# A change to a kernel

A Trainium2 kernel in Tile for eight cores. Each change is traced through the code before it is run; then its result is given, and at the end why.

## The inputs

From the reference program:

~~~python
kernel_name = 'mk_conv_attn_hybrid_d2_conv_nchw512_r2_1d8b85'
~~~

The reference program's inputs, by name, type and shape, before any split over the cores:

~~~text
x: bfloat16 [8, 256, 32, 32]
L0_conv_gn_w: bfloat16 [256]
L0_conv_gn_b: bfloat16 [256]
L0_conv_w_qkv: bfloat16 [768, 256]
L0_conv_b_qkv: bfloat16 [768]
L0_conv_w_proj: bfloat16 [256, 256]
L0_conv_b_proj: bfloat16 [256]
L1_attn_Wqk: bfloat16 [256, 512]
L1_attn_bqk: bfloat16 [512]
L1_attn_lepe_w: bfloat16 [256, 1, 3]
L1_attn_lepe_b: bfloat16 [256]
L1_ffn_fc1_w: bfloat16 [1024, 256]
L1_ffn_fc1_b: bfloat16 [1024]
L1_ffn_fc2_w: bfloat16 [128, 1024]
L1_ffn_fc2_b: bfloat16 [128]
~~~

## The kernel

This version passes the check below. Lines that stand in the diff are not repeated here, as marked.

~~~python
import math
import numpy as np
import ml_dtypes
from concourse import mybir
from concourse.libnrt import (
    TRN2_NUM_CORES_PER_NODE,
    PhysicalAddress,
    get_dma_mask_from_physical,
    logical_to_physical_core_id,
)
BF = mybir.dt.bfloat16
F32 = mybir.dt.float32
# ... lines 13 to 19 stand in the diff
    p = np.arange(128)
    parts = {}
    parts["ident"] = np.eye(128)
    parts["gn"] = (p[:, None] // 8 == p[None, :] // 8) / 8.0
    c = np.eye(256) - 1.0 / 256
    parts["cen"] = np.concatenate([c[:128], c[128:]], axis=1)
    n, m = 128, 256
    pos = np.linspace(0.0, 1.0, m, dtype=np.float32) * np.float32(n - 1)
    i0 = np.clip(np.floor(pos).astype(np.int32), 0, n - 2)
    w = pos - i0
    g = np.zeros((m, m))
    ch = np.arange(m)
    for cp in range(m):
        g[cp, ch // 2 == i0[cp]] += 0.5 * (1 - w[cp])
        g[cp, ch // 2 == i0[cp] + 1] += 0.5 * w[cp]
    parts["g"] = np.concatenate([g[:128], g[128:]], axis=1)
    parts["e"] = 0.5 * (ch[None, :] // 2 == p[:, None])
    parts["pair"] = -0.25 * (p[:, None] // 2 == p[None, :] // 2)
    parts["mask"] = 1.0 * (p[:, None] // 32 == p[None, :] // 32)
    rot = np.zeros((128, 128))
    for d in range(128):
        if d % 32 < 16:
            rot[d, d + 16] = -1.0
        else:
            rot[d, d - 16] = 1.0
    parts["rot"] = rot
    parts["rott"] = rot.T
    inv = 1.0 / 10000.0 ** (np.arange(0, 32, 2) / 32.0)
    t = np.arange(1024)
    ang = t[:, None] * inv[None, :]
    parts["cosc"] = np.cos(ang).T[p % 16]
    parts["sinc"] = np.sin(ang).T[p % 16]
    parts["cost"] = np.cos(ang).reshape(8, 128, 16).transpose(1, 0, 2).reshape(128, 128)
    parts["sint"] = np.sin(ang).reshape(8, 128, 16).transpose(1, 0, 2).reshape(128, 128)
    off = 0
    cols = {}
    for k, v in parts.items():
        cols[k] = (off, v.shape[1])
        off += v.shape[1]
    arr = np.concatenate([v.astype(np.float32) for v in parts.values()], axis=1)
    return np.ascontiguousarray(arr.astype(ml_dtypes.bfloat16)), cols
def kernel(tc, ins, outs):
    nc = tc.nc
    out = outs[0]
    arr, cols = _consts()
    cdram = nc.inline_tensor(arr, name="hyb_consts")
    scale = 1.0 / math.sqrt(32.0)
    with (
        tc.sbuf_pool(name="const", bufs=1) as cp,
        tc.sbuf_pool(name="big", bufs=1) as bp,
        tc.sbuf_pool(name="work", bufs=2) as wp,
        tc.psum_pool(name="ps", bufs=1) as pp,
    ):
        def ps(nm, tag="s"):
            return pp.tile([128, 1024], F32, name=nm, tag=tag, bufs=3 if tag == "s" else 1)
        res = bp.tile([128, 2, 2, 512], BF, name="res")
# ... lines 76 to 97 stand in the diff
        bv = cp.tile([128, 256], BF, name="bv")
        nc.vector.memset(bv[:], 0.0)
        nc.gpsimd.dma_start(
# ... lines 101 to 191 stand in the diff
                for h in range(2):
# ... lines 193 to 289 stand in the diff
            for m in range(2):
                mm(pv[:, 0:512], lhsT=onem[:], rhs=sq[:, m * 512:(m + 1) * 512], start=(m == 0), stop=(m == 1))
            rs = wp.tile([128, 512], F32, name="rs")
            nc.scalar.activation(out=rs[:], in_=pv[:, 0:512], func=ACT.Ln, bias=epsc[:, 0:1])
# ... lines 294 to 326 stand in the diff
                tok = 1 + n * 512 + t * 128
                o = pk[:, t * 256:(t + 1) * 256]
                for k in range(2):
                    mm(o, lhsT=y1[:, k, tok:tok + 128], rhs=wqk[:, k, 256:512], start=(k == 0), stop=False)
# ... lines 331 to 345 stand in the diff
        mask = C("mask")
        pkv = ps("pkv", "a")
        for m in range(2):
            ms = slice(m * 128, (m + 1) * 128)
            for i, (l, rr) in enumerate(((kt, None), (kc, vv), (ks, vv))):
                o = pkv[:, m * 512 + i * 128:m * 512 + (i + 1) * 128]
                for t in range(8):
                    mm(o, lhsT=l[:, t, ms], rhs=onek[:] if rr is None else rr[:, t, ms], start=(t == 0), stop=(t == 7))
            nc.vector.tensor_mul(out=bd[:, m, :], in0=pkv[:, m * 512:m * 512 + 128], in1=mask)
            for i in range(2):
                nc.vector.scalar_tensor_tensor(out=ab[:, m, i, :], in0=pkv[:, m * 512 + (1 + i) * 128:m * 512 + (2 + i) * 128], scalar=1.0 / 1024, in1=mask, op0=ALU.mult, op1=ALU.mult)
        pm = ps("pm")
        for m in range(2):
            o = pm[:, m * 512:m * 512 + 128]
            mm(o, lhsT=ident, rhs=ab[:, m, 0, :], start=True, stop=False)
            mm(o, lhsT=C("rott"), rhs=ab[:, m, 1, :], start=False, stop=True)
            o = pm[:, m * 512 + 128:m * 512 + 256]
# ... lines 363 to 368 stand in the diff
        for n in range(2):
# ... lines 370 to 414 stand in the diff
                mm(o, lhsT=C("pair"), rhs=sp[:, m, ns], start=True, stop=False)
                for b in range(8):
                    mm(o, lhsT=w2e[:, b, m * 128:(m + 1) * 128], rhs=hg[:, b, :], start=False, stop=(b == 7))
                nc.vector.scalar_tensor_tensor(
                    out=res[:, n, m, :].rearrange("p (i two) -> p i two", two=2),
                    in0=o.unsqueeze(2).to_broadcast([128, 256, 2]),
                    scalar=fb[:, m:m + 1],
                    in1=w2[:, m, H[n]].rearrange("p (i two) -> p i two", two=2),
                    op0=ALU.add, op1=ALU.add,
                )
        ov = out.rearrange("r (m p) h w -> p r m (h w)", p=128)
        with tc.collective(replica_groups=[list(range(8))], shared_outs=[obuf[:]], sems=2) as cc:
            for arm in tc.SwitchCoreId([mybir.EngineType.Pool, mybir.EngineType.SP], n=TRN2_NUM_CORES_PER_NODE):
                me = arm.logical % 8
                node = arm.node_id_4
                root = logical_to_physical_core_id(arm.logical - me, node)
                pa = PhysicalAddress.from_phys(root, node_id=node)
                mask_ = get_dma_mask_from_physical(arm.pa.phys, root)
                if not me:
                    cc.wait_entry_barrier(synchronizes=[obuf[:]])
                for n in range(2):
                    if me:
                        cc.remote_dma(
                            obuf[:, n, me].rearrange("p m c -> p (m c)"),
                            res[:, n].rearrange("p m c -> p (m c)"),
                            remote_sem=cc.sems[n], pid=pa.pnc, routing_id=pa.rid, dma_engine_mask=mask_,
                        )
                    else:
                        nc.sync.dma_start(out=ov[:, 0, :, H[n]], in_=res[:, n])
                        inc = 0
                        for r in range(1, 8):
                            sp_ = logical_to_physical_core_id(arm.logical + r, node)
                            inc += bin(get_dma_mask_from_physical(sp_, root)).count("1")
                        cc.wait_inc(cc.sems[n], inc, acquire=[obuf[:, n]])
                        for r in range(1, 8):
                            nc.sync.dma_start(out=ov[:, r, :, H[n]], in_=obuf[:, n, r])
~~~

## The check

Each version is built for the chip and then run in the instruction-level simulator with its race detector on. The run must end, and the outputs must be finite and agree with the reference within bounds. A version can fail by a data race, a semaphore race, a deadlock, NaN or inf, wrong values, a read of memory that it has not written, or a refusal by the build. The simulator fills memory that was never written with NaN and refuses most reads of bytes that still belong to an earlier tile. Tile gives a tile its slot at its first write; tiles of one tag take their slots in the order in which the code first writes them, while other ready work may be reordered; a deadlock over slots is found when the kernel is built. The race detector takes semaphore waits and drains, with what follows from them, as order. Queue order serves between TensorE's matmuls and transposes, except in the row-tile case below; on another engine it does not order a compute instruction's write after an earlier compute instruction's read, whatever the distance. It also counts as data races, when nothing orders them, two engines on one PSUM bank and 32-partition quadrant, reads included; two matmuls from different row tiles of one tiling mode into one bank and quadrant; and two Pool instructions in which different Q7 cores both read or both write the same 16 partitions, the cores being counted from each operand's start partition. A wait on an engine's compute instruction covers its earlier compute instructions. Most reads of SBUF or PSUM bytes last written under another tensor's name are refused, padding included.

## Change 1, to the kernel above

~~~diff
--- before.py
+++ after.py
@@ -13,7 +13,7 @@
 ACT = mybir.ActivationFunctionType
 ALU = mybir.AluOpType
 AX = mybir.AxisListType
-_CONST_COLS = {}
+NWARM = 12
 def input_shard_spec():
     return {"x": (("core_a", "core_b", "hbm"), None, None, None)}
 def _consts():
@@ -76,22 +76,20 @@
         obuf = bp.tile([128, 2, 8, 2, 512], BF, name="obuf")
         xs = bp.tile([128, 2, 1024], BF, name="xs", tag="sh_xs")
         xin = ins["x"][0].rearrange("(m p) h w -> p m (h w)", p=128)
-        nc.sync.dma_start(out=xs[:, 0, :], in_=xin[:, 0, :])
-        nc.scalar.dma_start(out=xs[:, 1, :], in_=xin[:, 1, :])
         cst = cp.tile([128, arr.shape[1]], BF, name="cst")
-        early = cols["cen"][0]
-        nc.gpsimd.dma_start(out=cst[:, :early], in_=cdram[:, :early])
         wq = bp.tile([128, 6, 256], BF, name="wq")
-        nc.sync.dma_start(out=wq[:], in_=ins["L0_conv_w_qkv"].rearrange("(b p) c -> p b c", p=128))
-        def C(name, a=0, b=None):
-            o, n = cols[name]
-            return cst[:, o + a:o + (n if b is None else b)]
         st = cp.tile([16, 128], BF, name="st")
         two = lambda k: ins[k].rearrange("(a b) -> a b", b=128)
         bqkv = ins["L0_conv_b_qkv"].rearrange("(g h w) -> g h w", g=2, w=96)
         st3 = st[:].rearrange("r (h w) -> r h w", w=32)
+        early = cols["cen"][0]
+        nc.sync.dma_start(out=xs[:, 0, :], in_=xin[:, 0, :])
+        nc.scalar.dma_start(out=xs[:, 1, :], in_=xin[:, 1, :])
+        nc.sync.dma_start(out=cst[:, :early], in_=cdram[:, :early])
         nc.scalar.dma_start(out=st[0:2, :], in_=two("L0_conv_gn_w"))
+        nc.sync.dma_start(out=wq[:], in_=ins["L0_conv_w_qkv"].rearrange("(b p) c -> p b c", p=128))
         nc.scalar.dma_start(out=st[2:4, :], in_=two("L0_conv_gn_b"))
+        nc.scalar.preload_act_table_set("natural_log_exp_and_others")
         for g in range(2):
             nc.gpsimd.dma_start(out=st3[4 + g:5 + g], in_=bqkv[g:g + 1, :, 0:32])
             nc.gpsimd.dma_start(out=st3[6 + g:7 + g], in_=bqkv[g:g + 1, :, 32:64])
@@ -101,91 +99,86 @@
             out=bv[0:1, :].rearrange("p (h w) -> p h w", w=32),
             in_=ins["L0_conv_b_qkv"].rearrange("(o h w) -> o h w", o=1, w=96)[:, :, 64:96],
         )
-        nc.scalar.dma_start(out=st[8:10, :], in_=two("L0_conv_b_proj"))
-        nc.scalar.dma_start(out=st[10:12, :], in_=two("L1_attn_lepe_b"))
-        nc.scalar.dma_start(out=st[12:13, :], in_=two("L1_ffn_fc2_b"))
-        lw = cp.tile([2, 384], BF, name="lw")
-        nc.scalar.dma_start(out=lw[:], in_=ins["L1_attn_lepe_w"].rearrange("(a b) o k -> a (b o k)", a=2))
-        wpj = bp.tile([128, 2, 256], BF, name="wpj")
-        nc.sync.dma_start(out=wpj[:], in_=ins["L0_conv_w_proj"].rearrange("(b p) c -> p b c", p=128))
-        nc.sync.dma_start(out=cst[:, early:], in_=cdram[:, early:])
-        wqk = bp.tile([128, 2, 512], BF, name="wqk")
-        nc.sync.dma_start(out=wqk[:], in_=ins["L1_attn_Wqk"].rearrange("(b p) c -> p b c", p=128))
-        f1 = bp.tile([128, 8, 256], BF, name="f1", tag="sh_f1")
-        nc.sync.dma_start(out=f1[:], in_=ins["L1_ffn_fc1_w"].rearrange("(b p) c -> p b c", p=128))
-        f2 = bp.tile([128, 1024], BF, name="f2")
-        nc.sync.dma_start(out=f2[:], in_=ins["L1_ffn_fc2_w"][:, :])
-        bk = cp.tile([128, 512], BF, name="bk")
-        nc.vector.memset(bk[:], 0.0)
-        nc.scalar.dma_start(out=bk[0:1, :], in_=ins["L1_attn_bqk"].rearrange("(o c) -> o c", o=1))
-        f1b = cp.tile([128, 1024], BF, name="f1b")
-        nc.vector.memset(f1b[:], 0.0)
-        nc.scalar.dma_start(out=f1b[0:1, :], in_=ins["L1_ffn_fc1_b"].rearrange("(o c) -> o c", o=1))
-        nc.scalar.preload_act_table_set("natural_log_exp_and_others")
+        nc.sync.dma_start(out=st[8:10, :], in_=two("L0_conv_b_proj"))
+        nc.sync.dma_start(out=st[10:12, :], in_=two("L1_attn_lepe_b"))
+        nc.sync.dma_start(out=st[12:13, :], in_=two("L1_ffn_fc2_b"))
         ones = cp.tile([128, 512], BF, name="ones")
         nc.vector.memset(ones[:], 1.0)
         onem = cp.tile([128, 128], BF, name="onem")
         nc.vector.memset(onem[:], 1.0 / 256)
         onek = cp.tile([128, 128], BF, name="onek")
         nc.vector.memset(onek[:], 1.0 / 1024)
+        epsc = cp.tile([128, 3], F32, name="epsc")
+        nc.vector.memset(epsc[:, 0:2], 1e-5)
+        nc.vector.memset(epsc[:, 2:3], 1e-6)
+        bk = cp.tile([128, 512], BF, name="bk")
+        nc.vector.memset(bk[:], 0.0)
+        def C(name, a=0, b=None):
+            o, n = cols[name]
+            return cst[:, o + a:o + (n if b is None else b)]
         ident = C("ident")
         mm = nc.tensor.matmul
-        colp = ps("colp")
-        mm(colp[:, 0:13], lhsT=st[0:13, :], rhs=ident[0:13, 0:13], start=True, stop=True)
-        lw3 = lw[:].rearrange("a (b k) -> a b k", k=3)
-        for j in range(3):
-            mm(colp[:, 13 + 2 * j:15 + 2 * j], lhsT=lw3[:, :, j], rhs=ident[0:2, 0:2], start=True, stop=True)
-        col = cp.tile([128, 24], F32, name="col")
-        nc.vector.tensor_copy(out=col[:, 0:19], in_=colp[:, 0:19])
-        wT = bp.tile([128, 2, 3, 256], BF, name="wT")
-        for k in range(2):
-            wtp = ps("wtp")
-            for b in range(6):
-                mm(wtp[:, b * 128:(b + 1) * 128], lhsT=wq[:, b, k * 128:(k + 1) * 128], rhs=ident, start=True, stop=True)
-            src = wtp[:, 0:768].rearrange("p (h j w) -> p h j w", j=3, w=32)
-            for j in range(3):
-                dst = wT[:, k, j, :].rearrange("p (h w) -> p h w", w=32)
-                if j == 2:
-                    nc.scalar.copy(out=dst, in_=src[:, :, j, :])
-                else:
-                    nc.vector.tensor_copy(out=dst, in_=src[:, :, j, :])
+        warm = ps("warm")
+        for i in range(NWARM):
+            mm(warm[:, 0:512], lhsT=ones[:, 0:128], rhs=ones[:], start=True, stop=True)
         s6 = wp.tile([128, 2, 2, 6], F32, name="s6", bufs=1)
         mv = wp.tile([128, 2, 2], F32, name="mv", bufs=1)
-        s4 = wp.tile([128, 2, 2], F32, name="s4", bufs=1)
         gnf = cp.tile([128, 128], F32, name="gnf")
         nc.gpsimd.tensor_copy(out=gnf[:], in_=C("gn"))
         for m in range(2):
             for h in range(2):
                 nc.vector.bn_stats(out=s6[:, m, h, :], in_=xs[:, m, h * 512:(h + 1) * 512])
             nc.vector.bn_aggr(out=mv[:, m, :], in_=s6[:, m, :, :].rearrange("p a b -> p (a b)"))
-        nc.vector.tensor_copy(out=s4[:, 0, :], in_=mv[:, :, 0])
-        nc.vector.tensor_mul(out=s4[:, 1, :], in0=mv[:, :, 0], in1=mv[:, :, 0])
-        nc.vector.tensor_add(out=s4[:, 1, :], in0=s4[:, 1, :], in1=mv[:, :, 1])
+            nc.vector.scalar_tensor_tensor(out=mv[:, m, 1:2], in0=mv[:, m, 0:1], scalar=mv[:, m, 0:1], in1=mv[:, m, 1:2], op0=ALU.mult, op1=ALU.add)
         gp = ps("gp")
-        mm(gp[:, 0:4], lhsT=gnf[:], rhs=s4[:].rearrange("p a b -> p (a b)"), start=True, stop=True)
-        gs = wp.tile([128, 4], F32, name="gs", bufs=1)
-        nc.vector.tensor_copy(out=gs[:], in_=gp[:, 0:4])
+        mm(gp[:, 0:4], lhsT=gnf[:], rhs=mv[:].rearrange("p a b -> p (a b)"), start=True, stop=True)
+        gs = wp.tile([128, 2, 2], F32, name="gs", bufs=1)
+        nc.vector.tensor_copy(out=gs[:].rearrange("p a b -> p (a b)"), in_=gp[:, 0:4])
         gv = wp.tile([128, 2], F32, name="gv", bufs=1)
-        nc.vector.tensor_mul(out=gv[:], in0=gs[:, 0:2], in1=gs[:, 0:2])
-        nc.vector.tensor_sub(out=gv[:], in0=gs[:, 2:4], in1=gv[:])
-        epsc = cp.tile([128, 3], F32, name="epsc")
-        nc.vector.memset(epsc[:, 0:2], 1e-5)
-        nc.vector.memset(epsc[:, 2:3], 1e-6)
+        nc.vector.tensor_mul(out=gv[:], in0=gs[:, :, 0], in1=gs[:, :, 0])
+        nc.vector.tensor_sub(out=gv[:], in0=gs[:, :, 1], in1=gv[:])
         nc.scalar.activation(out=gv[:], in_=gv[:], func=ACT.Ln, bias=epsc[:, 0:1])
         nc.scalar.activation(out=gv[:], in_=gv[:], func=ACT.Exp, scale=-0.5)
+        col = cp.tile([128, 24], F32, name="col")
+        colp = ps("colp")
+        mm(colp[:, 0:13], lhsT=st[0:13, :], rhs=ident[0:13, 0:13], start=True, stop=True)
+        nc.vector.tensor_copy(out=col[:, 0:13], in_=colp[:, 0:13])
+        wT = bp.tile([128, 2, 3, 256], BF, name="wT")
+        for k in range(2):
+            wtp = ps("wtp")
+            for b in range(6):
+                mm(wtp[:, b * 128:(b + 1) * 128], lhsT=wq[:, b, k * 128:(k + 1) * 128], rhs=ident, start=True, stop=True)
+            src = wtp[:, 0:768].rearrange("p (h j w) -> p j h w", j=3, w=32)
+            nc.scalar.copy(out=wT[:, k].rearrange("p j (h w) -> p j h w", w=32), in_=src)
         gA = wp.tile([128, 2], F32, name="gA", bufs=1)
         gB = wp.tile([128, 2], F32, name="gB", bufs=1)
         nc.vector.tensor_mul(out=gA[:], in0=gv[:], in1=col[:, 0:2])
-        nc.vector.tensor_mul(out=gB[:], in0=gs[:, 0:2], in1=gA[:])
+        nc.vector.tensor_mul(out=gB[:], in0=gs[:, :, 0], in1=gA[:])
         nc.vector.tensor_sub(out=gB[:], in0=col[:, 2:4], in1=gB[:])
         xn = bp.tile([128, 2, 1024], BF, name="xn", tag="sh_xn")
         for m in range(2):
             nc.vector.tensor_scalar(out=xn[:, m, :], in0=xs[:, m, :], scalar1=gA[:, m:m + 1], scalar2=gB[:, m:m + 1], op0=ALU.mult, op1=ALU.add)
+        wpj = bp.tile([128, 2, 256], BF, name="wpj")
+        wqk = bp.tile([128, 2, 512], BF, name="wqk")
+        f1 = bp.tile([128, 8, 256], BF, name="f1", tag="sh_f1")
+        f2 = bp.tile([128, 1024], BF, name="f2")
+        lw = cp.tile([2, 384], BF, name="lw")
+        st2 = cp.tile([8, 128], BF, name="st2")
+        nc.sync.dma_start(out=cst[:, early:], in_=cdram[:, early:])
+        nc.sync.dma_start(out=wpj[:], in_=ins["L0_conv_w_proj"].rearrange("(b p) c -> p b c", p=128))
+        nc.sync.dma_start(out=f1[:], in_=ins["L1_ffn_fc1_w"].rearrange("(b p) c -> p b c", p=128))
+        nc.sync.dma_start(out=f2[:], in_=ins["L1_ffn_fc2_w"][:, :])
+        nc.sync.dma_start(out=lw[:], in_=ins["L1_attn_lepe_w"].rearrange("(a b) o k -> a (b o k)", a=2))
+        nc.sync.dma_start(out=st2[:], in_=two("L1_ffn_fc1_b"))
+        nc.sync.dma_start(out=bk[0:1, :], in_=ins["L1_attn_bqk"].rearrange("(o c) -> o c", o=1))
+        nc.sync.dma_start(out=wqk[:], in_=ins["L1_attn_Wqk"].rearrange("(b p) c -> p b c", p=128))
         xb = bp.tile([128, 2, 1024], BF, name="xb")
-        for m in range(2):
-            nc.gpsimd.tensor_scalar(out=xb[:, m, :], in0=xs[:, m, :], scalar1=col[:, 8 + m:9 + m], scalar2=1.0, op0=ALU.add, op1=ALU.mult)
-        qk = bp.tile([128, 2, 2, 1024], BF, name="qk")
-        vt = bp.tile([128, 8, 256], BF, name="vt")
+        xbl = bp.tile([128, 2, 1024], BF, name="xbl")
+        qk = bp.tile([128, 2, 2, 1024], BF, name="qk", tag="sh_qk")
+        kf = bp.tile([128, 2, 1024], BF, name="kf", tag="sh_kf")
+        vt = bp.tile([128, 8, 256], BF, name="vt", tag="sh_vt")
+        fac = cp.tile([128, 2], F32, name="fac")
+        flag = cp.tile([128, 2], F32, name="flag")
         def proj_qk(g):
             for j in range(2):
                 p = ps("pqk")
@@ -193,97 +186,189 @@
                     for k in range(2):
                         mm(p[:, h * 512:(h + 1) * 512], lhsT=wT[:, k, j, g * 128:(g + 1) * 128], rhs=xn[:, k, h * 512:(h + 1) * 512], start=(k == 0), stop=(k == 1))
                 bias = col[:, 4 + 2 * j + g:5 + 2 * j + g]
-                if j == 0:
-                    nc.vector.tensor_scalar(out=qk[:, j, g, :], in0=p[:], scalar1=bias, scalar2=scale, op0=ALU.add, op1=ALU.mult)
+                if j == 0 or g == 1:
+                    nc.vector.tensor_scalar(out=qk[:, j, g, :], in0=p[:], scalar1=bias, scalar2=scale if j == 0 else 1.0, op0=ALU.add, op1=ALU.mult)
                 else:
                     nc.scalar.activation(out=qk[:, j, g, :], in_=p[:], func=ACT.Identity, bias=bias)
+        def proj_v():
+            for tt in range(2):
+                p = ps("pv", "a")
+                for t in range(4):
+                    sl = p[:, t * 256:(t + 1) * 256]
+                    tok = (tt * 4 + t) * 128
+                    for k in range(2):
+                        mm(sl, lhsT=xn[:, k, tok:tok + 128], rhs=wT[:, k, 2, :], start=(k == 0), stop=False)
+                    mm(sl, lhsT=ones[:, 0:128], rhs=bv[:], start=False, stop=True)
+                nc.vector.tensor_copy(out=vt[:, tt * 4:tt * 4 + 4, :], in_=p[:].rearrange("p (t c) -> p t c", c=256))
+        def bound(g):
+            nq = wp.tile([128, 2], F32, name="nq")
+            for j in range(2):
+                q2 = wp.tile([128, 1024], BF, name="q2")
+                nc.gpsimd.tensor_mul(out=q2[:], in0=qk[:, j, g, :], in1=qk[:, j, g, :])
+                p = ps("pn")
+                for h in range(2):
+                    mm(p[:, h * 512:(h + 1) * 512], lhsT=C("mask"), rhs=q2[:, h * 512:(h + 1) * 512], start=True, stop=True)
+                nc.vector.tensor_reduce(out=nq[:, j:j + 1], in_=p[:], axis=AX.X, op=ALU.max)
+            b2 = wp.tile([128, 2], F32, name="b2")
+            nc.vector.tensor_scalar(out=b2[:, 0:1], in0=nq[:, 0:1], scalar1=nq[:, 1:2], scalar2=4096.0 / 6084.0, op0=ALU.mult, op1=ALU.mult)
+            nc.vector.tensor_scalar(out=flag[:, g:g + 1], in0=b2[:, 0:1], scalar1=4096.0, scalar2=1.0, op0=ALU.is_gt, op1=ALU.mult)
+            nc.vector.tensor_scalar(out=b2[:, 0:1], in0=b2[:, 0:1], scalar1=4096.0, scalar2=1.0, op0=ALU.max, op1=ALU.mult)
+            nc.vector.reciprocal(out=b2[:, 1:2], in_=b2[:, 0:1])
+            nc.vector.tensor_scalar(out=fac[:, g:g + 1], in0=b2[:, 1:2], scalar1=4096.0, scalar2=1.0, op0=ALU.mult, op1=ALU.mult)
+            nc.vector.tensor_scalar(out=kf[:, g, :], in0=qk[:, 1, g, :], scalar1=fac[:, g:g + 1], scalar2=1.0, op0=ALU.mult, op1=ALU.mult)
         proj_qk(0)
-        for tt in range(2):
-            p = ps("pv", "a" if tt == 0 else "s")
-            for t in range(4):
-                sl = p[:, t * 256:(t + 1) * 256]
-                tok = (tt * 4 + t) * 128
-                for k in range(2):
-                    mm(sl, lhsT=xn[:, k, tok:tok + 128], rhs=wT[:, k, 2, :], start=(k == 0), stop=False)
-                mm(sl, lhsT=ones[:, 0:128], rhs=bv[:], start=False, stop=True)
-            nc.vector.tensor_copy(out=vt[:, tt * 4:tt * 4 + 4, :], in_=p[:].rearrange("p (t c) -> p t c", c=256))
-        proj_qk(1)
         a_sb = bp.tile([128, 2, 1024], BF, name="a_sb")
-        for g in range(2):
-            pa = ps("pa", "a")
-            for j in range(8):
-                z4 = wp.tile([128, 4], F32, name="z4", bufs=3)
-                nm = wp.tile([128, 4], F32, name="nm", bufs=3)
-                es = []
+        def scores(ksrc, g, j, hh):
+            s = ps("sc")
+            r = slice(32 * hh, 32 * hh + 32)
+            for h in range(2):
+                mm(s[:, h * 512:(h + 1) * 512], lhsT=ksrc[r, j * 128:(j + 1) * 128], rhs=qk[r, 0, g, h * 512:(h + 1) * 512], start=True, stop=True)
+            return s
+        def exps(g, j, exact, accum):
+            e4 = wp.tile([128, 4, 1024], BF, name="e4", bufs=3)
+            z4 = wp.tile([128, 4], F32, name="z4", bufs=3)
+            nm = wp.tile([128, 4], F32, name="nm", bufs=3) if exact else None
+            for hh in range(4):
+                s = scores(qk[:, 1, g, :] if exact else kf[:, g, :], g, j, hh)
+                kw = {}
+                if exact:
+                    nc.vector.tensor_reduce(out=nm[:, hh:hh + 1], in_=s[:], axis=AX.X, op=ALU.max, negate=True)
+                    kw["bias"] = nm[:, hh:hh + 1]
+                if accum:
+                    kw["accum_out"] = z4[:, hh:hh + 1]
+                nc.scalar.activation(out=e4[:, hh, :], in_=s[:], func=ACT.Exp, **kw)
+            if not accum:
+                h1 = wp.tile([128, 4, 512], BF, name="h1", tag="w4", bufs=3)
+                nc.vector.tensor_add(out=h1[:], in0=e4[:, :, 0:512], in1=e4[:, :, 512:1024])
+                nc.vector.tensor_add(out=h1[:, :, 0:256], in0=h1[:, :, 0:256], in1=h1[:, :, 256:512])
+                nc.vector.tensor_add(out=h1[:, :, 0:128], in0=h1[:, :, 0:128], in1=h1[:, :, 128:256])
+                nc.vector.tensor_reduce(out=z4[:], in_=h1[:, :, 0:128], axis=AX.X, op=ALU.add)
+            rz = wp.tile([128, 4], F32, name="rz", bufs=3)
+            nc.vector.reciprocal(out=rz[:], in_=z4[:])
+            return e4, rz
+        def weigh(pa, g, j, e4, rz):
+            vn = wp.tile([128, 4, 32], BF, name="vn", bufs=3)
+            nc.vector.tensor_tensor(out=vn[:], in0=vt[:, j, g * 128:(g + 1) * 128].rearrange("p (h w) -> p h w", w=32), in1=rz[:].unsqueeze(2).to_broadcast([128, 4, 32]), op=ALU.mult)
+            for h in range(2):
                 for hh in range(4):
-                    s = ps("sc")
-                    r = slice(32 * hh, 32 * hh + 32)
-                    for h in range(2):
-                        mm(s[:, h * 512:(h + 1) * 512], lhsT=qk[r, 1, g, j * 128:(j + 1) * 128], rhs=qk[r, 0, g, h * 512:(h + 1) * 512], start=True, stop=True)
-                    nc.vector.tensor_reduce(out=nm[:, hh:hh + 1], in_=s[:], axis=AX.X, op=ALU.max, negate=True)
-                    e = wp.tile([128, 1024], BF, name="e", bufs=9)
-                    nc.scalar.activation(out=e[:], in_=s[:], func=ACT.Exp, bias=nm[:, hh:hh + 1], accum_out=z4[:, hh:hh + 1])
-                    es.append(e)
-                rz = wp.tile([128, 4], F32, name="rz", bufs=3)
-                nc.vector.reciprocal(out=rz[:], in_=z4[:])
-                vn = wp.tile([128, 4, 32], BF, name="vn", bufs=3)
-                nc.vector.tensor_tensor(out=vn[:], in0=vt[:, j, g * 128:(g + 1) * 128].rearrange("p (h w) -> p h w", w=32), in1=rz[:].unsqueeze(2).to_broadcast([128, 4, 32]), op=ALU.mult)
-                for h in range(2):
-                    for hh in range(4):
-                        mm(pa[32 * hh:32 * hh + 32, h * 512:(h + 1) * 512], lhsT=vn[:, hh, :], rhs=es[hh][:, h * 512:(h + 1) * 512], start=(j == 0), stop=(j == 7), tile_position=(0, 32 * hh), skip_group_check=True)
-            nc.vector.tensor_copy(out=a_sb[:, g, :], in_=pa[:])
+                    mm(pa[32 * hh:32 * hh + 32, h * 512:(h + 1) * 512], lhsT=vn[:, hh, :], rhs=e4[:, hh, h * 512:(h + 1) * 512], start=(j == 0), stop=(j == 7), tile_position=(0, 32 * hh), skip_group_check=True)
         wpT = bp.tile([128, 2, 512], BF, name="wpT")
-        for k in range(2):
+        f1t = bp.tile([128, 2, 1024], BF, name="f1t", tag="sh_f1t")
+        f1e = bp.tile([128, 2, 1024], BF, name="f1e")
+        w2e = bp.tile([128, 8, 256], BF, name="w2e")
+        fb = cp.tile([128, 2], F32, name="fb")
+        fcol = cp.tile([128, 1], BF, name="fcol")
+        dg = cp.tile([128, 3, 2, 128], BF, name="dg")
+        gb = cp.tile([128, 8], F32, name="gb")
+        xbc = bp.tile([128, 2, 1024], BF, name="xbc")
+        def prep_x():
+            for m in range(2):
+                nc.gpsimd.tensor_scalar(out=xb[:, m, :], in0=xs[:, m, :], scalar1=col[:, 8 + m:9 + m], scalar2=1.0, op0=ALU.add, op1=ALU.mult)
+            for m in range(2):
+                nc.gpsimd.tensor_scalar(out=xbl[:, m, :], in0=xb[:, m, :], scalar1=col[:, 10 + m:11 + m], scalar2=1.0, op0=ALU.add, op1=ALU.mult)
+        def prep_small():
+            p = ps("smp")
+            lw3 = lw[:].rearrange("a (b k) -> a b k", k=3)
+            for j in range(3):
+                mm(p[:, 2 * j:2 + 2 * j], lhsT=lw3[:, :, j], rhs=ident[0:2, 0:2], start=True, stop=True)
+            mm(p[:, 8:16], lhsT=st2[:], rhs=ident[0:8, 0:8], start=True, stop=True)
+            nc.vector.tensor_copy(out=col[:, 13:19], in_=p[:, 0:6])
+            nc.vector.tensor_copy(out=gb[:], in_=p[:, 8:16])
+            nc.vector.tensor_copy(out=fcol[:], in_=col[:, 12:13])
+            for m in range(2):
+                mm(p[:, 512 + m:513 + m], lhsT=C("e", m * 128, m * 128 + 128), rhs=fcol[:], start=True, stop=True)
+            nc.vector.tensor_copy(out=fb[:], in_=p[:, 512:514])
+            for j in range(3):
+                for m in range(2):
+                    nc.gpsimd.tensor_scalar(out=dg[:, j, m, :], in0=ident, scalar1=col[:, 13 + 2 * j + m:14 + 2 * j + m], scalar2=1.0, op0=ALU.mult, op1=ALU.mult)
+        def prep_wp(k):
             p = ps("wpp")
             for kk in range(2):
                 mm(p[:, 512:768], lhsT=wpj[:, kk, k * 128:(k + 1) * 128], rhs=C("cen", kk * 256, kk * 256 + 256), start=(kk == 0), stop=(kk == 1))
             for kk in range(2):
                 mm(p[:, kk * 128:(kk + 1) * 128], lhsT=wpj[:, kk, k * 128:(k + 1) * 128], rhs=ident, start=True, stop=True)
-            nc.vector.tensor_copy(out=wpT[:, k, 0:256], in_=p[:, 0:256])
-            nc.vector.tensor_copy(out=wpT[:, k, 256:512], in_=p[:, 512:768])
-        f1t = bp.tile([128, 2, 1024], BF, name="f1t", tag="sh_f1t")
-        for k in range(2):
+            nc.vector.tensor_copy(out=wpT[:, k, :].rearrange("p (a b) -> p a b", a=2), in_=p[:].rearrange("p (a b) -> p a b", a=2)[:, :, 0:256])
+        def prep_f1t(k):
             p = ps("f1p")
             for b in range(8):
                 mm(p[:, b * 128:(b + 1) * 128], lhsT=f1[:, b, k * 128:(k + 1) * 128], rhs=ident, start=True, stop=True)
             nc.vector.tensor_copy(out=f1t[:, k, :], in_=p[:])
-        f1e = bp.tile([128, 2, 1024], BF, name="f1e")
-        for mo in range(2):
+        def prep_f1e(mo):
             p = ps("f1ep")
             for h in range(2):
                 for k in range(2):
                     mm(p[:, h * 512:(h + 1) * 512], lhsT=C("g", k * 256 + mo * 128, k * 256 + mo * 128 + 128), rhs=f1t[:, k, h * 512:(h + 1) * 512], start=(k == 0), stop=(k == 1))
             nc.vector.tensor_copy(out=f1e[:, mo, :], in_=p[:])
-        w2e = bp.tile([128, 8, 256], BF, name="w2e")
-        for hf in range(2):
+        def prep_w2e(hf):
             p = ps("w2p")
             for b in range(4):
                 mm(p[:, b * 256:(b + 1) * 256], lhsT=f2[:, (hf * 4 + b) * 128:(hf * 4 + b + 1) * 128], rhs=C("e"), start=True, stop=True)
             nc.vector.tensor_copy(out=w2e[:, hf * 4:hf * 4 + 4, :], in_=p[:].rearrange("p (b c) -> p b c", c=256))
-        fb = cp.tile([128, 2], F32, name="fb")
-        fcol = cp.tile([128, 1], BF, name="fcol")
-        nc.vector.tensor_copy(out=fcol[:], in_=col[:, 12:13])
-        p = ps("fbp")
-        for m in range(2):
-            mm(p[:, m:m + 1], lhsT=C("e", m * 128, m * 128 + 128), rhs=fcol[:], start=True, stop=True)
-        nc.vector.tensor_copy(out=fb[:], in_=p[:, 0:2])
-        dg = cp.tile([128, 3, 2, 128], BF, name="dg")
-        for j in range(3):
-            for m in range(2):
-                nc.gpsimd.tensor_scalar(out=dg[:, j, m, :], in0=ident, scalar1=col[:, 13 + 2 * j + m:14 + 2 * j + m], scalar2=1.0, op0=ALU.mult, op1=ALU.mult)
+        def prep_xbc(m):
+            p = ps("xbcp")
+            for h in range(2):
+                for k in range(2):
+                    mm(p[:, h * 512:(h + 1) * 512], lhsT=C("cen", k * 256 + m * 128, k * 256 + m * 128 + 128), rhs=xb[:, k, h * 512:(h + 1) * 512], start=(k == 0), stop=(k == 1))
+            nc.vector.tensor_copy(out=xbc[:, m, :], in_=p[:])
         y1 = bp.tile([128, 2, 1026], BF, name="y1")
-        nc.vector.memset(y1[:, :, 0:1], 0.0)
-        nc.vector.memset(y1[:, :, 1025:1026], 0.0)
-        qs_ = bp.tile([128, 2, 1024], BF, name="qs_")
-        qc = bp.tile([128, 2, 1024], BF, name="qc")
-        qn = bp.tile([128, 2, 1024], BF, name="qn")
+        nc.gpsimd.memset(y1[:, :, 0:1], 0.0)
+        nc.gpsimd.memset(y1[:, :, 1025:1026], 0.0)
+        flagi = cp.tile([1, 2], mybir.dt.int32, name="flagi")
+        def prep_flag():
+            p = ps("flp")
+            f16 = cp.tile([128, 2], BF, name="f16")
+            nc.vector.tensor_copy(out=f16[:], in_=flag[:])
+            mm(p[:, 0:2], lhsT=ones[:, 0:128], rhs=f16[:], start=True, stop=True)
+            fs = wp.tile([1, 2], F32, name="fs", bufs=1)
+            nc.vector.tensor_copy(out=fs[:], in_=p[0:1, 0:2])
+            nc.vector.tensor_tensor(out=flagi[:, 0:1], in0=fs[:, 0:1], in1=fs[:, 1:2], op=ALU.add)
+        side = {
+            (0, 0): [proj_v, lambda: bound(0), prep_x],
+            (0, 1): [lambda: proj_qk(1)],
+            (0, 2): [lambda: bound(1)],
+            (0, 3): [prep_small, prep_flag],
+            (0, 4): [lambda: prep_wp(0), lambda: prep_wp(1)],
+            (0, 5): [lambda: prep_f1t(0)],
+            (0, 6): [lambda: prep_f1t(1)],
+            (0, 7): [lambda: prep_xbc(0)],
+            (1, 0): [lambda: prep_xbc(1)],
+            (1, 1): [lambda: prep_f1e(0)],
+            (1, 2): [lambda: prep_f1e(1)],
+            (1, 3): [lambda: prep_w2e(0)],
+            (1, 4): [lambda: prep_w2e(1)],
+        }
+        for g in range(2):
+            prev = None
+            pa = None
+            for j in range(8):
+                exact = (g, j) == (0, 0)
+                cur = exps(g, j, exact, exact or (g, j) == (1, 7))
+                for fn in side.get((g, j), ()):
+                    fn()
+                if prev is not None:
+                    if pa is None:
+                        pa = ps("pa", "a")
+                    weigh(pa, g, j - 1, *prev)
+                prev = cur
+            weigh(pa, g, 7, *prev)
+            nc.vector.tensor_copy(out=a_sb[:, g, :], in_=pa[:])
+        bad = nc.values_load(flagi[0:1, 0:1], min_val=0, max_val=256)
+        with tc.If(bad > 0):
+            for g in range(2):
+                pa = ps("pax", "a")
+                for j in range(8):
+                    weigh(pa, g, j, *exps(g, j, True, True))
+                nc.vector.tensor_copy(out=a_sb[:, g, :], in_=pa[:])
+        qcs = bp.tile([128, 2, 2, 1024], BF, name="qcs", tag="sh_qk")
+        qc, qs_ = qcs[:, 0], qcs[:, 1]
+        qn = bp.tile([128, 2, 1024], BF, name="qn", tag="sh_kf")
         kt = bp.tile([128, 8, 256], BF, name="kt")
         kc = bp.tile([128, 8, 256], BF, name="kc", tag="sh_f1")
         ks = bp.tile([128, 8, 256], BF, name="ks", tag="sh_f1t")
         vv = bp.tile([128, 8, 256], BF, name="vv")
         H = [slice(0, 512), slice(512, 1024)]
         v3 = lambda t: t[:].rearrange("p (m c) -> p m c", m=2)
-        def layer_norm(pc, eps):
+        def rstd(pc):
             sq = wp.tile([128, 1024], BF, name="sq")
             nc.scalar.activation(out=sq[:], in_=pc[:], func=ACT.Square)
             pv = ps("pvar", "a")
@@ -294,33 +379,22 @@
             nc.scalar.activation(out=rs[:], in_=rs[:], func=ACT.Exp, scale=-0.5)
             return rs
         def elu1(dst, src):
-            u = wp.tile([128, 1024], F32, name="u")
+            u = wp.tile([128, 1024], F32, name="u", tag="w4", bufs=3)
             e = wp.tile([128, 1024], BF, name="eu")
             sh = (lambda t: v3(t)) if len(src.shape) == 3 else (lambda t: t[:])
             nc.scalar.activation(out=sh(u), in_=src, func=ACT.Relu, scale=-1.0)
             nc.scalar.activation(out=sh(e), in_=sh(u), func=ACT.Exp, scale=-1.0)
-            nc.vector.scalar_tensor_tensor(out=dst, in0=src, scalar=0.0, in1=sh(e), op0=ALU.max, op1=ALU.add)
-        for n in range(2):
+            nc.vector.scalar_tensor_tensor(out=dst, in0=src, scalar=1.0, in1=sh(e), op0=ALU.add, op1=ALU.max)
+        def ln1(n):
             pc = ps("pc")
             for m in range(2):
                 o = pc[:, m * 512:(m + 1) * 512]
-                for k in range(2):
-                    mm(o, lhsT=C("cen", k * 256 + m * 128, k * 256 + m * 128 + 128), rhs=xb[:, k, H[n]], start=(k == 0), stop=False)
+                mm(o, lhsT=ident, rhs=xbc[:, m, H[n]], start=True, stop=False)
                 for k in range(2):
                     mm(o, lhsT=wpT[:, k, 256 + m * 128:256 + m * 128 + 128], rhs=a_sb[:, k, H[n]], start=False, stop=(k == 1))
-            rs = layer_norm(pc, 0)
-            yv = y1[:, :, 1 + n * 512:1 + n * 512 + 512]
-            nc.vector.tensor_tensor(out=yv, in0=v3(pc), in1=rs[:].unsqueeze(1).to_broadcast([128, 2, 512]), op=ALU.mult)
-            pq = ps("pq")
-            for m in range(2):
-                o = pq[:, m * 512:(m + 1) * 512]
-                for k in range(2):
-                    mm(o, lhsT=wqk[:, k, m * 128:(m + 1) * 128], rhs=yv[:, k, :], start=(k == 0), stop=False)
-                mm(o, lhsT=bk[:, m * 128:(m + 1) * 128], rhs=ones[:], start=False, stop=True)
-            elu1(qn[:, :, H[n]], v3(pq))
-            for m in range(2):
-                nc.vector.tensor_mul(out=qc[:, m, H[n]], in0=qn[:, m, H[n]], in1=C("cosc", n * 512, n * 512 + 512))
-                nc.gpsimd.tensor_mul(out=qs_[:, m, H[n]], in0=qn[:, m, H[n]], in1=C("sinc", n * 512, n * 512 + 512))
+            rs = rstd(pc)
+            nc.vector.tensor_tensor(out=y1[:, :, 1 + n * 512:513 + n * 512], in0=v3(pc), in1=rs[:].unsqueeze(1).to_broadcast([128, 2, 512]), op=ALU.mult)
+        def keys(n):
             pk = ps("pk")
             pv2 = ps("pv2")
             for t in range(4):
@@ -331,15 +405,41 @@
                     mm(pv2[:, t * 256 + k * 128:t * 256 + (k + 1) * 128], lhsT=y1[:, k, tok:tok + 128], rhs=ident, start=True, stop=True)
                 mm(o, lhsT=ones[:, 0:128], rhs=bk[:, 256:512], start=False, stop=True)
             t4 = slice(n * 4, n * 4 + 4)
-            nc.scalar.copy(out=vv[:, t4, :], in_=pv2[:].rearrange("p (t c) -> p t c", c=256))
             elu1(kt[:, t4, :].rearrange("p t c -> p (t c)"), pk[:])
+            nc.vector.tensor_copy(out=vv[:, t4, :], in_=pv2[:].rearrange("p (t c) -> p t c", c=256))
             for t in range(4):
                 tt = n * 4 + t
                 kin = kt[:, tt, :].rearrange("p (h w) -> p h w", w=16)
                 cb = C("cost", tt * 16, tt * 16 + 16).unsqueeze(1).to_broadcast([128, 16, 16])
                 sb = C("sint", tt * 16, tt * 16 + 16).unsqueeze(1).to_broadcast([128, 16, 16])
                 nc.vector.tensor_mul(out=kc[:, tt, :].rearrange("p (h w) -> p h w", w=16), in0=kin, in1=cb)
-                nc.gpsimd.tensor_mul(out=ks[:, tt, :].rearrange("p (h w) -> p h w", w=16), in0=kin, in1=sb)
+                eng = nc.gpsimd if t % 2 == 0 else nc.vector
+                eng.tensor_mul(out=ks[:, tt, :].rearrange("p (h w) -> p h w", w=16), in0=kin, in1=sb)
+        def queries(n):
+            pq = ps("pq")
+            for m in range(2):
+                o = pq[:, m * 512:(m + 1) * 512]
+                for k in range(2):
+                    mm(o, lhsT=wqk[:, k, m * 128:(m + 1) * 128], rhs=y1[:, k, 1 + n * 512:513 + n * 512], start=(k == 0), stop=False)
+                mm(o, lhsT=bk[:, m * 128:(m + 1) * 128], rhs=ones[:], start=False, stop=True)
+            elu1(qn[:, :, H[n]], v3(pq))
+            nc.vector.tensor_mul(out=qc[:, :, H[n]], in0=qn[:, :, H[n]], in1=C("cosc", n * 512, n * 512 + 512).unsqueeze(1).to_broadcast([128, 2, 512]))
+            nc.gpsimd.tensor_mul(out=qs_[:, :, H[n]], in0=qn[:, :, H[n]], in1=C("sinc", n * 512, n * 512 + 512).unsqueeze(1).to_broadcast([128, 2, 512]))
+        uu = bp.tile([128, 2, 1024], BF, name="uu", tag="sh_vt")
+        def resid(n):
+            pu = ps("pu")
+            for m in range(2):
+                o = pu[:, m * 512:(m + 1) * 512]
+                for k in range(2):
+                    mm(o, lhsT=wpT[:, k, m * 128:m * 128 + 128], rhs=a_sb[:, k, H[n]], start=(k == 0), stop=False)
+                for j in range(3):
+                    mm(o, lhsT=dg[:, j, m, :], rhs=y1[:, m, n * 512 + j:n * 512 + j + 512], start=False, stop=(j == 2))
+            nc.vector.tensor_tensor(out=uu[:, :, H[n]], in0=v3(pu), in1=xbl[:, :, H[n]], op=ALU.add)
+        ln1(0)
+        ln1(1)
+        keys(0)
+        keys(1)
+        queries(0)
         M12 = wp.tile([128, 2, 2, 128], BF, name="M12", bufs=1)
         bd = wp.tile([128, 2, 128], BF, name="bd", bufs=1)
         ab = wp.tile([128, 2, 2, 128], BF, name="ab", bufs=1)
@@ -363,6 +463,9 @@
             mm(o, lhsT=C("rot"), rhs=ab[:, m, 0, :], start=True, stop=False)
             mm(o, lhsT=ident, rhs=ab[:, m, 1, :], start=False, stop=True)
             nc.vector.tensor_copy(out=M12[:, m].rearrange("p a b -> p (a b)"), in_=pm[:, m * 512:m * 512 + 256])
+        queries(1)
+        resid(0)
+        resid(1)
         t2 = bp.tile([128, 2, 1024], BF, name="t2", tag="sh_xn")
         w2 = bp.tile([128, 2, 1024], BF, name="w2", tag="sh_xs")
         sp = bp.tile([128, 2, 512], BF, name="sp")
@@ -370,45 +473,39 @@
             pd = ps("pd")
             for m in range(2):
                 mm(pd[:, m * 512:(m + 1) * 512], lhsT=bd[:, m, :], rhs=qn[:, m, H[n]], start=True, stop=True)
-            zl = wp.tile([128, 1024], F32, name="zl", bufs=1)
+            zl = wp.tile([128, 1024], F32, name="zl", tag="w4", bufs=3)
             zb = wp.tile([128, 2, 512], BF, name="zb")
             nc.scalar.activation(out=zl[:], in_=pd[:], func=ACT.Ln, bias=epsc[:, 2:3])
             nc.scalar.activation(out=zb[:], in_=v3(zl), func=ACT.Exp, scale=-1.0)
-            nc.vector.tensor_mul(out=qc[:, :, H[n]], in0=qc[:, :, H[n]], in1=zb[:])
-            nc.vector.tensor_mul(out=qs_[:, :, H[n]], in0=qs_[:, :, H[n]], in1=zb[:])
             pt = ps("pt")
             for m in range(2):
                 o = pt[:, m * 512:(m + 1) * 512]
-                mm(o, lhsT=ident, rhs=xb[:, m, H[n]], start=True, stop=False)
-                for k in range(2):
-                    mm(o, lhsT=wpT[:, k, m * 128:m * 128 + 128], rhs=a_sb[:, k, H[n]], start=False, stop=False)
-                for j in range(3):
-                    mm(o, lhsT=dg[:, j, m, :], rhs=y1[:, m, n * 512 + j:n * 512 + j + 512], start=False, stop=False)
-                mm(o, lhsT=M12[:, m, 0, :], rhs=qc[:, m, H[n]], start=False, stop=False)
+                mm(o, lhsT=M12[:, m, 0, :], rhs=qc[:, m, H[n]], start=True, stop=False)
                 mm(o, lhsT=M12[:, m, 1, :], rhs=qs_[:, m, H[n]], start=False, stop=True)
-                nc.scalar.activation(out=t2[:, m, H[n]], in_=o, func=ACT.Identity, bias=col[:, 10 + m:11 + m])
+            t2n = t2[:, :, H[n]]
+            nc.vector.tensor_tensor(out=t2n, in0=v3(pt), in1=zb[:], op=ALU.mult)
+            nc.vector.tensor_add(out=t2n, in0=t2n, in1=uu[:, :, H[n]])
             pc2 = ps("pc2")
             for m in range(2):
                 for k in range(2):
                     mm(pc2[:, m * 512:(m + 1) * 512], lhsT=C("cen", k * 256 + m * 128, k * 256 + m * 128 + 128), rhs=t2[:, k, H[n]], start=(k == 0), stop=(k == 1))
-            rs = layer_norm(pc2, 0)
+            rs = rstd(pc2)
             y2 = wp.tile([128, 2, 512], BF, name="y2")
             nc.vector.tensor_tensor(out=y2[:], in0=v3(pc2), in1=rs[:].unsqueeze(1).to_broadcast([128, 2, 512]), op=ALU.mult)
+            y2p = y2[:].rearrange("p m (i two) -> p m i two", two=2)
+            nc.vector.tensor_add(out=sp[:, :, n * 256:(n + 1) * 256], in0=y2p[:, :, :, 0], in1=y2p[:, :, :, 1])
             nc.vector.tensor_add(out=w2[:, :, H[n]], in0=t2[:, :, H[n]], in1=y2[:])
-            y2p = y2[:].rearrange("p m (i two) -> p m i two", two=2)
-            nc.gpsimd.tensor_add(out=sp[:, :, n * 256:(n + 1) * 256], in0=y2p[:, :, :, 0], in1=y2p[:, :, :, 1])
         for n in range(2):
             ns = slice(n * 256, (n + 1) * 256)
-            hg = wp.tile([128, 8, 256], BF, name="hg")
+            hg = wp.tile([128, 8, 256], BF, name="hg", tag="w4", bufs=3)
             for hb in range(2):
                 ph = ps("ph")
                 for b in range(4):
                     o = ph[:, b * 256:(b + 1) * 256]
                     bb = hb * 4 + b
                     for k in range(2):
-                        mm(o, lhsT=f1e[:, k, bb * 128:(bb + 1) * 128], rhs=sp[:, k, ns], start=(k == 0), stop=False)
-                    mm(o, lhsT=f1b[:, bb * 128:(bb + 1) * 128], rhs=ones[:, 0:256], start=False, stop=True)
-                nc.scalar.activation(out=hg[:, hb * 4:hb * 4 + 4, :], in_=ph[:].rearrange("p (b c) -> p b c", c=256), func=ACT.Gelu)
+                        mm(o, lhsT=f1e[:, k, bb * 128:(bb + 1) * 128], rhs=sp[:, k, ns], start=(k == 0), stop=(k == 1))
+                    nc.scalar.activation(out=hg[:, bb, :], in_=o, func=ACT.Gelu, bias=gb[:, bb:bb + 1])
             po = ps("po", "a")
             for m in range(2):
                 o = po[:, m * 256:(m + 1) * 256]
~~~

### Trace

1. The hunks in order.
   - `_CONST_COLS` gives way to `NWARM`.
   - The loads are reordered over the queues. `cst[:, :early]` moves to sync, and `f1b` is dropped for `st2`/`gb`.
   - Twelve warm matmuls go into `ps("warm")`. The group norm uses `mv` in place, and `col` is written in two parts.
   - Attention: `kf` is scaled by `bound`, exponentials run without a maximum, `e4` holds four heads, and side work is spread over j. `flagi`, `values_load` and a `tc.If` add a fallback.
   - Second layer: it is split into `ln1`, `keys`, `queries`, `resid`. New tag sharing is `sh_qk`, `sh_kf`, `sh_vt`, `w4`.
   - Tail: `zb` is applied after the M12 product, the pair sum moves to VectorE, and Gelu takes its bias from `gb`.

2. Constants. Does anything read `cst` before it is written? `early = cols["cen"][0]` is 128+128 = 256, covering ident and gn. Everything up to `proj_qk(0)` uses only those two. `C("mask")` in `bound` comes after the `cst[:, early:]` DMA in the code. Rows of `st`: 0:2, 2:4, 4 to 7 (g=0,1), 8:10, 10:12, 12:13. The matmul reads `st[0:13]`, so all are written.

3. Is `col` complete where read? `tensor_copy(out=col[:, 0:13]...)` precedes gA, gB and biases 4 to 7. Columns 13 to 18 come from `prep_small`, whose `dg` loop follows in the same function. Columns 19 to 23 are not read.

4. Group norm layout. `mv[:, m, 1:2]` becomes mean*mean+var. The rhs order is (m0 mean, m0 ex2, m1 mean, m1 ex2), and `gs[:, :, 0]`/`gs[:, :, 1]` pick means and second moments. Indices agree.

5. PSUM tag "s": three slots of two banks, six banks, plus "a" with two, makes eight. `warm` takes slot 0 and has no reader. Does that hold the slot? Its accessors are only matmuls, so it ends with them. The next in slot 0 is `wtp` (after `gp`, `colp`), also TensorE with K=128, so TensorE order serves.

6. Row tiles. `scores` uses K=32 at rows 32*hh. Could two row tiles write one bank unordered? Each hh takes a new `sc` tile; a reused slot waits for the ACT Exp that read both banks of the previous one. `smp` uses K=2 and K=8, both at row 0, then K=128 in bank 1; all written columns are read by VectorE. `flp` writes bank 0 only and is read. No crossing remains.

7. Tag "a", one slot, first-write order. At (0,0) `proj_v` takes it twice, each drained by `tensor_copy` into `vt`. `pa` is requested at j=1 after the side list, so no `pv` is wanted while `pa` lives. g=0 ends with the `a_sb` copy; g=1 takes `pa` at j=1. Its side functions use only "s". Then `pax`, `pvar`, `pkv`, `po`, each drained. No slot cycle.

8. Pipelining of j. `e4`, `z4`, `rz` have three slots; at j=1 cur and prev are live, two. `w4` has three: h1, then u, zl, hg, each 128x4096 bytes (4*512*2, 1024*4, 1024*4, 8*256*2). Each is fully written before it is read. h1's in-place folds align out with in0 exactly.

9. Who writes `kf` before its read? (0,0) is exact and uses `qk[:, 1, 0]`. `bound(0)` runs in side (0,0), so (0,1) has `kf[:, 0]`. `proj_qk(1)` is at (0,1), `bound(1)` at (0,2), and g=1 begins later. `prep_flag` at (0,3) reads both columns of `flag`, both written.

10. Overflow without maximum? q already carries `scale`. b2 = nq0*nq1*4096/6084, so the flag rises at |s| bound above 78. exp(78) is about 7.5e33 and 1024 of them 7.7e36, below 3.4e38. If exceeded, fac = 6084/B² pulls the bound to 6084/B, below 78, and the flag sends all j through the exact branch. The lower side, exp(-78), is about 1e-34; its reciprocal is finite. The bf16 folds cost about a rounding each, and z4 is F32.

11. Flag. fs sums are at most 128 each, so flagi[0,0] is 0 to 256, matching `max_val=256`. Column 1 is neither written nor read. The If body rewrites `a_sb` from `qk` and `vt`, still live because `qcs` and `uu` are first written later in the code. The builder's handling of `values_load` is not printed.

12. Shared slots. `sh_qk`: 8192 bytes for `qk` and `qcs`. `sh_kf`: kf and qn, 4096. `sh_vt`: 8*256*2 = 4096 = uu. t2 over xn (last read by `proj_qk(1)`), w2 over xs (last read in `prep_x`). f1 to kc: last read in `prep_f1t(1)`. All old reads precede the new first writes, and each new tile is written before its reads.

13. Space. Removed: f1b 2048, qs_/qc 8192, u/zl/hg slots 8192 net. Added: xbl, xbc 8192, e4 6144 more, q2 4096. Growth is near zero.

14. Engine legality. Pool ops read qk, xs, xb, ident, kin, qn: all SBUF, as the Trainium skill requires of an engine with no PSUM port. VectorE ops have at most one PSUM tensor input: `pt` with `zb`, `pu` with `xbl`, `pq` with e. Pool operands start at partition 0, so Q7 cores keep their partitions.

15. Algebra of the tail. Does `zb` commute with M12? bd comes from kt times constant onek, masked to 32-blocks, so pd is constant within a head; M12 stays within heads. It commutes. `resid` holds the wpT, dg and xb + lepe bias terms that left `pt`. y1 is complete there: `ln1(0)`, `ln1(1)` and both edge memsets (columns 0, 1025) precede. elu: max(x+1, exp(min(x,0))) equals the old form, since exp(x) ≥ 1+x.

16. FFN. gb[c,b] = fc1_b[128b+c] from st2[8,128]; Gelu on block bb uses `gb[:, bb:bb+1]`. Two blocks share a bank (256*4 = 1024 bytes each), so ACT reads block b beside PE writing b+1. The Trainium skill calls two engines in one bank and quadrant a collision; both accesses are on the one tile `ph`, and Tile serializes same-bank pairs of two engines within a tensor. The bits cleared by the next start belong to a finished group.

17. `wT` copy: out [p,3,8,32] and in from columns 0:768, all written. `prep_wp` reads 0:256 and 512:768, exactly the written columns.

18. Weighing: no fault was found. The riskiest new access is the runtime branch rewriting `a_sb`, with `qk` reused afterwards; `qcs = bp.tile(... tag="sh_qk")` after the If, released only after its readers, closes it. The residual doubt is the builder's treatment of `values_load` and `tc.If`. The forecast is a pass.

Verdict before the run: it passes the check (chance of passing: 72 in 100).

### Result

The version passed the check.

## Why change 1 passed

A near version read memory that it had not written, or went out of bounds:

~~~text
concourse.bass_interp.WorkerFailure: Worker process crashed during simulation: 1 (exit code 1), 2 (exit code 1), 3 (exit code 1), 4 (exit code 1), 5 (exit code 1), 6 (exit code 1), 7 (exit code 1), 8 (exit code 1)
Worker 1 raised RuntimeError: Attempt to read data for sbuf tensor vt_221 (id: 38) accessed memory that's uninitialized
(The other workers' errors are in this exception's `raised`, and on stderr.)
~~~

From that version to this one:

~~~diff
--- before.py
+++ after.py
@@ -246,8 +246,8 @@
             rz = wp.tile([128, 4], F32, name="rz", bufs=3)
             nc.vector.reciprocal(out=rz[:], in_=z4[:])
+            return e4, rz
+        def weigh(pa, g, j, e4, rz):
             vn = wp.tile([128, 4, 32], BF, name="vn", bufs=3)
             nc.vector.tensor_tensor(out=vn[:], in0=vt[:, j, g * 128:(g + 1) * 128].rearrange("p (h w) -> p h w", w=32), in1=rz[:].unsqueeze(2).to_broadcast([128, 4, 32]), op=ALU.mult)
-            return e4, vn
-        def weigh(pa, j, e4, vn):
             for h in range(2):
                 for hh in range(4):
@@ -349,7 +349,7 @@
                     if pa is None:
                         pa = ps("pa", "a")
-                    weigh(pa, j - 1, *prev)
+                    weigh(pa, g, j - 1, *prev)
                 prev = cur
-            weigh(pa, 7, *prev)
+            weigh(pa, g, 7, *prev)
             nc.vector.tensor_copy(out=a_sb[:, g, :], in_=pa[:])
         bad = nc.values_load(flagi[0:1, 0:1], min_val=0, max_val=256)
@@ -358,5 +358,5 @@
                 pa = ps("pax", "a")
                 for j in range(8):
-                    weigh(pa, j, *exps(g, j, True, True))
+                    weigh(pa, g, j, *exps(g, j, True, True))
                 nc.vector.tensor_copy(out=a_sb[:, g, :], in_=pa[:])
         qcs = bp.tile([128, 2, 2, 1024], BF, name="qcs", tag="sh_qk")
~~~

The delicate spot is the value tile at the first trip. Hunk 4 moves the projection that fills `vt` out of the straight code before attention and into side work: `(0, 0): [proj_v, lambda: bound(0), prep_x]`. The loop calls `exps(...)` first and runs the side list after it, so any read of `vt` inside `exps` at g=0, j=0 is traced before a write exists. Tile derives its waits from the access order it traces; such a read gets no edge from the later copy.

The passing version keeps the read out of `exps`, which returns `e4, rz`. The line `vn[:] ... in0=vt[:, j, g * 128:(g + 1) * 128]` stands in `weigh`, first called at j=1 as `weigh(pa, g, j - 1, *prev)`. By then `proj_v` has written t 0 to 3 and 4 to 7 of `vt` through its one `tensor_copy` line, run once for each `tt`.

The near version computed `vn` inside `exps`. Its message names `vt_221`, "accessed memory that's uninitialized", and the differing lines are exactly that move. The message does not name the instruction, but the `vn` product is the only reader of `vt` in the code, and only at g=0, j=0 does it come before `proj_v`. The deciding rule is the check's refusal of unwritten reads, together with the code's order. The run before the change was protected because both `vt` halves were copied ahead of the attention loop.

On a chip. No chip run of this version is shown, and a pass in the simulator leaves that open.

The trace in hindsight. The forecast was right, but its reasons miss the real risk. Step 7 came nearest: it noted that `proj_v` drains into `vt` at (0,0) and that `pa` is requested at j=1 after the side list. That order decides the case, yet the step used it only for slots. Step 9 asked who writes `kf` before its read; no step asked the same of `vt`. Step 18 named the `tc.If` rewrite as riskiest.

Step 13 recounts to 18432 bytes removed against 18432 added, apart from small tiles, and step 10's bound of 78 holds.

The result settles for the build and simulator the doubt over `values_load` and `tc.If`, which rested on unprinted builder behaviour. It does not show that the exact branch was taken.

To carry over. When a producer moves into a side list that runs after the current trip's main call, check for the part of every tile it fills that the first trip's main call does not read that part, and that its reader runs after the list.
